# A change to a kernel

A Trainium2 kernel in raw Bass. Each change is traced through the code before it is run; then its result is given, and at the end why.

## The inputs

From the reference program:

~~~python
kernel_name = 'mk_gnn_resnorm_d2_gnn_r16_b51d02'
~~~

The reference program's inputs, by name, type and shape:

~~~text
x: float32 [6250, 32]
src: int32 [106250]
dst: int32 [106250]
edge_attr_3: float32 [106250, 3]
edge_weight: float32 [106250]
edge_weight1: float32 [106250, 1]
L0_gnn_Wl: float32 [3, 32, 256]
L0_gnn_bl: float32 [3, 256]
L0_gnn_Wr: float32 [3, 32, 256]
L0_gnn_br: float32 [3, 256]
L0_gnn_att: float32 [3, 8, 32]
L0_gnn_conv_bias: float32 [3, 32]
L0_gnn_bn_gamma: float32 [3, 32]
L0_gnn_bn_beta: float32 [3, 32]
L1_gnn_w1: float32 [1, 64]
L1_gnn_b1: float32 [64]
L1_gnn_w2: float32 [64, 384]
L1_gnn_b2: float32 [384]
~~~

## The kernel

This version passes the check below. Parts that the changes do not touch are left out, as marked.

~~~python
import itertools
from contextlib import ExitStack
from math import pi, sqrt
import concourse.bass as bass
import numpy as np
from concourse import mybir
P = 128
N, C, H, LAYERS, E = 6250, 32, 8, 3, 106250
BLOCKS = -(-N // P)
NB = 4 * -(-BLOCKS // 4)
PAIR = 2 * P
PAIRS = -(-E // PAIR)
ROWS = PAIRS + 1
S6 = 6
BODIES = 8
GS = S6 * BODIES
NBODIES = 2 * -(-(PAIRS + BLOCKS - 1) // (2 * S6))
GROUPS = -(-NBODIES // BODIES)
LASTB = NBODIES - (GROUPS - 1) * BODIES
NS = NBODIES * S6
NSP = -(-NS // P) * P
KQ = NSP // P
J = 3
CH = 16
CW = J * PAIR
C1 = C + 1
HC = H * C
AGG = H * C1 + H
ZW = HC + H
BIG = 1.0e30
NOWHERE = 8192
NSLOPE = 0.2
EPS = 1e-5
SELF = NB // 2
ZS = SELF + NS
QS = NS // J + SELF
AGGS = NS + GROUPS + 1
NUMBERS = NBODIES + 1
AHEAD = 8
WIDE = 8 + 8 * 5
ALU = mybir.AluOpType
ACT = mybir.ActivationFunctionType
AX = mybir.AxisListType
F32, BF16, I32 = mybir.dt.float32, mybir.dt.bfloat16, mybir.dt.int32
F32R = mybir.dt.float32r
def steps_of(l, g, i, s):
    return l * NS + (g * BODIES + i) * S6 + s
def pin(engine, count):
    return count if isinstance(count, int) else engine.snap(count)
def gatv2_program(nc, x, src, dst, edge_w, edge_v, Wl, bl, Wr, br, att, conv_bias, gamma, beta,
                  w1, b1, w2, b2, out):
    ctx = ExitStack()
    with ctx:
        def sb(name, shape, dt=F32):
            return ctx.enter_context(nc.sbuf_tensor(name, shape, dt))
        def sem(name):
            return ctx.enter_context(nc.semaphore(name))
        def dram(name, shape, dt=F32):
            return nc.dram_tensor(name, shape, dt, kind="Internal").ap()
# ... lines 60 to 93 left out
        xg = sb("xg", [P, S6, 2, P + C])
        xs = sb("xs", [P, 2, GS, 2, C1])
# ... lines 96 to 123 left out
        at = sb("at", [P, 2, 3 * HC])
# ... lines 125 to 129 left out
        psum = ctx.enter_context(nc.psum_tensor("psum", [P, 8, 512], F32))
        def z_ps(r, lo=0, hi=ZW):
            return psum[:, 2 * r:2 * r + 2, lo:hi]
        def sums_ps(r):
            return psum[:, 6 + r, 0:9 * C].rearrange("p (g t) -> p g t", t=9)
        def xt_ps(r):
            return psum[:, 4 + r, :]
        def agg_ps(r):
            return psum[:, 6 + r, 0:AGG]
        lt_ps = psum[:, 0:2, :].rearrange("p a b -> p (a b)")[:, 0:CW]
        def tp_ps(j):
            return psum[:, (2, 3, 7)[j], 0:PAIR]
        def carver(flat):
            at = [0]
            def carve(shape, dt=F32, parts=P):
                n = int(np.prod(shape))
                a = flat[0:parts, at[0]:at[0] + (n if dt != BF16 else n // 2)]
                at[0] += n if dt != BF16 else n // 2
                assert at[0] <= flat.shape[1], at
                a = a if dt == F32 else a.bitcast(dt)
                if len(shape) == 1:
                    return a
                names = "abcd"[:len(shape)]
                return a.rearrange(f"p ({' '.join(names)}) -> p {' '.join(names)}", **dict(zip(names, shape)))
            return carve
        in_acc = carver(acc[:].rearrange("p a b -> p (a b)"))
        in_xs = carver(xs[:].rearrange("p a b c d -> p (a b c d)"))
        LANE = ROWS * PAIR // P
        dsti = in_acc([LANE], I32)
# ... lines 159 to 193 left out
        HELD = 96
        feat = xg
        vec = in_l1([NSP, 2, 3])
        unit = in_l1([NS, 2, 5])
        norm = in_l1([2, NS, 2])
        acc1 = in_l1([NB, C])
        wide = xs[:].rearrange("p a b c d -> p (a b c d)")[:, 2560:2560 + NB * WIDE].rearrange("p (b c) -> p b c", b=NB)
        wb = at[0:64].rearrange("p a b -> p (a b)").rearrange("p (s e) -> p s e", s=S6)
        rp = in_l1([C])
        tq = in_l1([3, 6, 24])
# ... lines 204 to 209 left out
        w2e = lg[:].rearrange("p k c h -> p (k c h)")[:, 0:384]
        pb = xs[:].rearrange("p a b c d -> p (a b c d)")[:, 0:S6 * 768].rearrange("p (a e i x) -> p a e i x", a=S6, e=2, i=3)
        w2raw = xs[:].rearrange("p a b c d -> p (a b c d)")[0:65, 2048:2048 + 384]
        w1c = sb("w1c", [64, 2])
        kwins = [xp[:].rearrange("p a b c -> p (a b c)")[:, 0:CW + 2], u_flat[:, 0:CW + 2]]
# ... lines 215 to 221 left out
        s_seq = sem("s_seq")
        s_kw = sem("s_kw")
        s_tr = sem("s_tr")
        s_trc = sem("s_trc")
        s_win = [sem(f"s_win{k}") for k in range(2)]
        s_flag = sem("s_flag")
        s_flst = sem("s_flst")
        s_ready = sem("s_ready")
        gat = [sem(f"gat{s}") for s in range(S6)]
        drl = [sem(f"drl{h}") for h in range(2)]
        front_done = sem("front_done")
        xt_done = sem("xt_done")
        xs_done = sem("xs_done")
        z_done = sem("z_done")
        u_done = sem("u_done")
        r_done = sem("r_done")
        lin_done = sem("lin_done")
        oht_done = sem("oht_done")
        abs_done = sem("abs_done")
        relu_done = sem("relu_done")
        px_done = sem("px_done")
        pm_done = sem("pm_done")
        agg_done = sem("agg_done")
        acc_done = sem("acc_done")
        idx_done = sem("idx_done")
# ... lines 247 to 305 left out
        def blocks_from(engine, t, j, n):
            regs = [engine.alloc_register(f"block{next(names)}") for _ in range(n)]
            engine.load(regs, brow[0:1, t * 8 + j:t * 8 + j + n] if isinstance(t, int) else brow[0:1, bass.ds(t * 8 + j, n)])
            return [engine.snap(r, donate=True, min_val=0, max_val=BLOCKS - 1) for r in regs]
        block = ctx.enter_context(nc.Block())
# ... lines 311 to 313 left out
        WEIGHT_LOADS = 18
        COUNTS, BOUNDS, MASKS, STEPS, SEQUENCES, FIELDS = range(1, 7)
        @block.sync
        def _(sp):
# ... lines 318 to 341 left out
            sp.dma_start(firstb[:], bass.AP(tensor=dlocs.tensor, offset=0,
                                            ap=[[0, H], [GS * PAIR, GROUPS]]),
                         allow_slow_non_contiguous=True).then_inc(s_kw, 16)
            for g in range(GROUPS + 2):
                if g >= 2:
                    sp.wait_ge(s_flag, 2 * (g - 2) + 2)
                    sp.dma_start(flags[:, g - 2, :], fl[:]).then_inc(s_flst, 16)
                if g < GROUPS:
                    sp.dma_start(kwins[g % 2], bass.AP(tensor=keys.tensor, offset=g * GS * PAIR,
                                                       ap=[[CW, CH], [0, H], [1, CW + 2]])).then_inc(s_win[g % 2], 16)
            sp.wait_ge(s_ready, 1)
            sp.dma_start(v_edges, vedge.rearrange("p k u f -> p (k u f)")).then_inc(s_seq, 16)
            sp.wait_ge(s_seq, 96)
            sp.wait_ge(s_flst, 16 * GROUPS)
            def load_places(l, g, i):
                for half in range(2):
                    n = steps_of(l, g, i, 3 * half)
                    k0 = (g * BODIES + i) * S6 + 3 * half
                    sp.wait_ge(oht_done, AHEAD + n - 3)
                    sp.dma_start(dr[:, 3 * half:3 * half + 3, :].rearrange("p s e -> p (s e)"),
                                 dlocs[0, bass.ds(k0 * PAIR, 3 * PAIR)].partition_broadcast(P)).then_inc(drl[half], 16)
            with sp.Fori(0, LAYERS) as l:
                sp.wait_ge(hl_new, l + 1)
                for k, part in enumerate((hn[:], x_lo, xn[:])):
                    sp.dma_start(table.rearrange("(p b) c -> p b c", p=P)[:, :, k * C:(k + 1) * C], part[:, 0:BLOCKS, :]).then_inc(tab_new, 16)
                with sp.Fori(0, GROUPS - 1) as g:
                    with sp.Fori(0, BODIES) as i:
                        load_places(l, g, i)
                    sp.wait_ge(c_end, l * GROUPS + g + 1)
                    sp.dma_start(fl[:], flags[:, bass.ds(g, 1), :].rearrange("p o w -> p (o w)")).then_inc(fl_done, 16)
                with sp.Fori(0, LASTB) as i:
                    load_places(l, GROUPS - 1, i)
                sp.wait_ge(c_end, (l + 1) * GROUPS)
                sp.dma_start(fl[:], flags[:, GROUPS - 1, :]).then_inc(fl_done, 16)
            sp.wait_ge(x_new, LAYERS + 1)
            sp.wait_ge(acc_done, AHEAD + LAYERS * AGGS + 1)
            sp.dma_start(hn[:, 0:BLOCKS, :], x).then_inc(x0_in, 16)
            sp.dma_start(vec.rearrange("p k e f -> p (k e f)"), v_edges).then_inc(v_in, 16)
            sp.dma_start(w2raw[0:64], w2).then_inc(v_in, 16)
            sp.dma_start(w2raw[64:65], b2.rearrange("(o k) -> o k", o=1)).then_inc(v_in, 16)
            sp.dma_start(w1c[:, 0:1], w1.rearrange("o q -> q o")).then_inc(v_in, 16)
            sp.dma_start(w1c[:, 1:2], b1.rearrange("(q o) -> q o", o=1)).then_inc(v_in, 16)
            sp.wait_ge(x_new, LAYERS + 2)
            sp.dma_start(table1.rearrange("(p b) c -> p b c", p=P), wide[:, 0:BLOCKS, :]).then_inc(tab_new, 16)
            with sp.Fori(0, NS // S6) as i:
                for half in range(2):
                    k0 = i * S6 + 3 * half
                    sp.wait_ge(hid_done, AHEAD + k0 - 3)
                    sp.dma_start(wb[:, 3 * half:3 * half + 3, :].rearrange("p s e -> p (s e)"),
                                 w_rows[0, bass.ds(k0 * PAIR, 3 * PAIR)].partition_broadcast(64)).then_inc(wbl[half], 16)
            sp.wait_ge(x_new, LAYERS + 3)
            sp.dma_start(out, xn[:, 0:BLOCKS, :]).then_inc(s_out, 16)
            sp.wait_ge(s_out, 16)
        @block.gpsimd
        def _(pool):
# ... lines 397 to 402 left out
            nc.gpsimd.iota(part_i[:, 0:1], pattern=[[1, 1]], base=0, channel_multiplier=1).then_inc(s_iota, 1)
            nc.gpsimd.memset(xg[:], 0.0)
            pool.wait_ge(s_set, STEPS)
            for table_rows, to, done in ((src, srow, s_rows), (dst, drow, s_rows), (edge_w, wrow, s_rows2), (edge_v, vrow, s_rows2)):
                for q in range(KQ):
                    nc.gpsimd.indirect_dma_start(
                        out=to[:, q, :], out_offset=None, in_=table_rows,
                        in_offset=bass.IndirectOffsetOnAxis(ap=tci[:, q:q + 1], axis=0)).then_inc(done, 16)
            def then():
                pool.sem_inc(passed, 1)
            def numbers(k, half):
                rows = srci[:, bass.ds(k, S6), :] if not isinstance(k, int) else srci[:, k:k + S6, :]
                nc.gpsimd.tensor_copy(idx[:, half * S6:half * S6 + S6, :], rows).then_inc(idx_done, 1)
            def attention_body(l, i):
                k0 = i * 2 * S6
                z0 = pin(pool, l * ZS + k0)
                m0 = pin(pool, l * NS + k0)
                copied = pin(pool, l * NUMBERS + i * 2)
                for s in range(2 * S6):
                    pool.wait_ge(front_done, AHEAD + z0 + s + 1 - S6)
                    pool.wait_ge(xs_done, AHEAD + m0 + s + 1 - S6)
                    if s % S6 == 0:
                        pool.wait_ge(idx_done, AHEAD + copied + s // S6 + 1)
                    for t in range(2):
                        then()
                        nc.gpsimd.indirect_dma_start(
                            out=xg[:, s % S6, t, 2 * C:5 * C], out_offset=None, in_=table,
                            in_offset=bass.IndirectOffsetOnAxis(ap=idx[:, s, t:t + 1], axis=0)).then_inc(gat[s % S6], 16)
                    if s % S6 == S6 - 1:
                        numbers(k0 + s + 1, 1 - s // S6)
            def self_rows(l, m, block, r):
                pool.wait_ge(gb_done, AHEAD + l * SELF + m - 1)
                two = bass.ds(block, 2) if not isinstance(block, int) else slice(block, block + 2)
                nc.gpsimd.tensor_tensor(
                    xp[:, r].rearrange("p b (h c) -> p b h c", h=H),
                    xn[:, two, :].unsqueeze(2).to_broadcast([P, 2, H, C]),
                    gate[:, 3, two, :].unsqueeze(3).to_broadcast([P, 2, H, C]),
                    ALU.mult).then_inc(xp_done, 1)
            pool.sem_inc(idx_done, AHEAD)
            pool.sem_inc(xp_done, AHEAD)
            pool.wait_ge(s_seq, 96)
            pool.wait_ge(s_ready, 1)
            nc.gpsimd.memset(acc[:], 0.0).then_inc(acc_done, 1)
            with pool.Fori(0, LAYERS) as l:
                pool.wait_ge(x_new, l + 1)
                then()
                numbers(0, 0)
                pool.wait_ge(tab_new, 48 * (l + 1))
                then()
                attention_body(l, 0)
                with pool.Fori(1, NBODIES // 2) as i:
                    attention_body(l, i)
                pool.wait_ge(f_g, l + 1)
                then()
                for r in range(2):
                    self_rows(l, r, 2 * r, r)
                with pool.Fori(1, SELF // 2) as i:
                    for r in range(2):
                        self_rows(l, i * 2 + r, i * 4 + 2 * r, r)
# ... lines 462 to 464 left out
            def gather1(k, s):
                pool.wait_ge(pa_done, HELD + k + 1 - S6)
                pool.wait_ge(pb_done, HELD + k + 1 - S6)
                then()
                for e in range(2):
                    nc.gpsimd.indirect_dma_start(
                        out=feat[:, s, e, 8:8 + WIDE], out_offset=None, in_=table1,
                        in_offset=bass.IndirectOffsetOnAxis(ap=idx[:, s, e:e + 1], axis=0)).then_inc(gat[s], 16)
            def numbers1(k, half):
                nc.gpsimd.tensor_copy(idx[:, 3 * half:3 * half + 3, :], srci[:, bass.ds(k, 3), :]).then_inc(idx_done, 1)
            def cross(i, half, batch):
                for s in range(3 * half, 3 * half + 3):
                    pool.wait_ge(gat[s], 32 * LAYERS * NBODIES + 32 * i + 32)
                f5 = feat[:, 3 * half:3 * half + 3].rearrange("p s e f -> p (s e) f")[:, :, 16:56].rearrange("p n (i v) -> p n i v", i=5)
                unit5 = unit[:, bass.ds(i * S6 + 3 * half, 3)].rearrange("p s e i -> p (s e) i")
# ... lines 480 to 489 left out
            def gathers1(i, half, batch, before):
                k = i * S6 + 3 * half
                pool.wait_ge(idx_done, AHEAD + LAYERS * NUMBERS + batch + 1)
                gather1(k, 3 * half)
                if before is not None:
                    cross(*before)
                for s in range(1, 3):
                    gather1(k + s, 3 * half + s)
# ... lines 498 to 501 left out
            numbers1(3, 1)
            with pool.Fori(0, NBODIES - 1) as i:
                gathers1(i, 1, 2 * i + 1, (i, 0, 2 * i))
                numbers1(i * S6 + S6, 0)
                gathers1(i + 1, 0, 2 * i + 2, (i, 1, 2 * i + 1))
                numbers1(i * S6 + S6 + 3, 1)
            gathers1(NBODIES - 1, 1, 2 * NBODIES - 1, (NBODIES - 1, 0, 2 * NBODIES - 2))
            cross(NBODIES - 1, 1, 2 * NBODIES - 1)
        @block.tensor
        def _(pe):
# ... lines 512 to 522 left out
            for r in range(2 * KQ):
                q, e = r // 2, slice((r % 2) * P, (r % 2) * P + P)
                if r >= 2:
                    pe.wait_ge(s_trc, r - 1)
# ... lines 527 to 537 left out
            def front(zk, mk, s, gathered, b):
                r = s % 2
                pe.wait_ge(gat[s], gathered + 32)
                pe.wait_ge(xt_done, AHEAD + zk - 1)
                for e in range(2):
                    pe.transpose(xt_ps(r)[:, e * P:(e + 1) * P], xg[:, s, e, 0:P], ident[:])
                if isinstance(b, tuple):
                    b = blocks_from(pe, b[0], b[1], 1)[0]
# ... lines 546 to 563 left out
            def aggregate(m, added, s):
                r = s % 2
                pe.wait_ge(relu_done, AHEAD + m + 1)
                pe.wait_ge(pm_done, AHEAD + m + 1)
                pe.wait_ge(px_done, AHEAD + m + 1)
                pe.wait_ge(acc_done, AHEAD + added + 1)
                for e in range(2):
                    last = pe.matmul(agg_ps(r), oh[:, s % 3, e, :], px[:, s % 3, e, :], start=(e == 0), stop=(e == 1))
                last.then_inc(agg_done, 1)
            def pe_body(l, g, i, a, b, ends_group):
# ... lines 574 to 580 left out
                for s in range(S6):
# ... lines 582 to 585 left out
                    if a and (s + 2 < S6 or not ends_group):
                        zed(l, z0 + (s + 2), s % 2)
            def pe_group(l, g, a, b, n=BODIES):
                with pe.Fori(0, n - 1) as i:
                    pe_body(l, g, i, a, b, False)
                pe_body(l, g, n - 1, a, b, True)
            def early_fronts(l, g, steps):
                for s in steps:
                    front(l * ZS + g * GS + s, l * NS + g * GS + s, s, (l * NBODIES + g * BODIES) * 32, (g * BODIES, 2 + s))
            def pe_maxima(l, g, more):
                q = l * GROUPS + g
                pe.wait_ge(r_done, AHEAD + l * ZS + ((g + 1) * GS if more else NS))
                for k in range(2 * J):
                    last = pe.transpose(lt_ps[:, k * P:(k + 1) * P], lg[:, k].rearrange("p c h -> p (c h)"), ident[:])
# ... lines 600 to 623 left out
            def self_front(l, m, r):
                pe.wait_ge(xw_done, AHEAD + l * SELF + m + 1)
                pe.wait_ge(xt_done, AHEAD + l * ZS + NS + m - 1)
                for e in range(2):
                    last = pe.transpose(xt_ps(r)[:, e * P:(e + 1) * P], xw[:, r, e, :], ident[:])
                last.then_inc(front_done, 1)
            def transposed_sums(l, m, r):
                pe.wait_ge(gb_done, AHEAD + l * SELF + m + 1)
                pe.wait_ge(at_done, AHEAD + l * SELF + m - 1)
                for e in range(2):
                    for j in range(2):
                        last = pe.transpose(psum[:, 2 * r, e * HC + j * P:e * HC + (j + 1) * P], gb[:, r, e, j * P:(j + 1) * P], ident[:])
                last.then_inc(gt_done, 1)
            def layer_output(l, m, r):
                pe.wait_ge(at_done, AHEAD + l * SELF + m + 1)
                pe.wait_ge(h_done, AHEAD + l * SELF + m - 1)
                for e in range(2):
                    for j in range(2):
                        last = pe.matmul(psum[:, 4 + r, e * C:(e + 1) * C], at[:, r, e * HC + j * P:e * HC + (j + 1) * P],
                                         wn[:, bass.ds(l, 1), j, :].rearrange("p o c -> p (o c)"),
                                         start=(j == 0), stop=(j == 1))
                last.then_inc(o_done, 1)
            with pe.Fori(0, LAYERS) as l:
                pe.wait_ge(x4_new, l + 1)
                early_fronts(l, 0, (0, 1, 2, 3))
                for s in range(2):
                    zed(l, l * ZS + s, s)
                pe_group(l, 0, True, False)
                with pe.Fori(1, GROUPS - 1) as g:
                    pe_maxima(l, g - 1, True)
                    pe_group(l, g, True, True)
                pe_maxima(l, GROUPS - 2, True)
                pe_group(l, GROUPS - 1, True, True, LASTB)
                for i in range(LASTB, BODIES):
                    pe_body(l, GROUPS - 1, i, False, True, True)
                pe_maxima(l, GROUPS - 1, False)
                pe_group(l, GROUPS, False, True, LASTB)
                for r in range(2):
                    self_front(l, r, r)
                with pe.Fori(0, SELF // 2 - 1) as i:
                    for r in range(2):
                        zed(l, l * ZS + NS + i * 2 + r, r)
                    for r in range(2):
                        self_front(l, i * 2 + 2 + r, r)
                for r in range(2):
                    zed(l, l * ZS + NS + SELF - 2 + r, r)
                transposed_sums(l, 0, 0)
                with pe.Fori(0, SELF // 2 - 1) as i:
                    for r in range(2):
                        transposed_sums(l, i * 2 + r + 1, 1 - r)
# ... lines 674 to 683 left out
            def radial(k, r):
                pe.wait_ge(hid_done, AHEAD + k + 1)
                pe.wait_ge(pa_done, HELD + k - 1)
                pe.wait_ge(pb_done, HELD + k - 1)
                for e in range(2):
                    rows = hid[:, r, e * P:(e + 1) * P]
                    last = pe.matmul(psum[:, 2 * r + e, 0:HC + P], rows, w2e[:], start=True, stop=True)
                last.then_inc(rr_done, 1)
# ... lines 692 to 707 left out
            for s in range(3):
                radial(s + 1, (s + 1) % 2)
            with pe.Fori(0, NS // S6 - 1) as i:
                for s in range(3):
                    radial(i * S6 + 3 + s + 1, s % 2)
# ... lines 713 to 715 left out
                    sum_messages(i * S6 + 3 + s, 3 + s, 2 * i + 1)
            for s in range(3):
                if s < 2:
                    radial(NS - 3 + s + 1, s % 2)
                sum_messages(NS - S6 + s, s, NS // 3 - 2)
            for s in range(3):
                sum_messages(NS - 3 + s, 3 + s, NS // 3 - 1)
        @block.scalar
        def _(act):
            op = nc.scalar
            act.sem_inc(xt_done, AHEAD)
            act.sem_inc(lin_done, AHEAD)
            act.sem_inc(xs_done, AHEAD)
            act.sem_inc(pm_done, AHEAD)
            act.sem_inc(abs_done, AHEAD)
            act.sem_inc(relu_done, AHEAD)
            act.sem_inc(xw_done, AHEAD)
            act.sem_inc(at_done, AHEAD)
            act.wait_ge(s_ready, 2)
            def one_hot(m, k, r):
                act.wait_ge(agg_done, AHEAD + m - 2)
                act.wait_ge(relu_done, AHEAD + m)
                for e in range(2):
                    last = op.activation(dist[:, e, :], iota_f[:], ACT.Abs,
                                         bias=ndloc[:, bass.ds(k, 1), e])
                last.then_inc(abs_done, 1)
                act.wait_ge(abs_done, AHEAD + m + 1)
                op.activation(oh[:, r], dist[:], ACT.Relu, bias=1.0, scale=-1.0).then_inc(relu_done, 1)
            def keep(zk, s):
                r = s % 2
                act.wait_ge(front_done, AHEAD + zk + 1)
                act.wait_ge(z_done, AHEAD + zk - 1)
                op.copy(xt[:, r, :].bitcast(F32R), xt_ps(r)[:, 0:PAIR]).then_inc(xt_done, 1)
            def keep_rows(ring, s):
                op.copy(xs[:].rearrange("p g s q c -> p (g s) q c")[:, bass.ds(ring, 1) if not isinstance(ring, int) else slice(ring, ring + 1), :, 0:C].rearrange("p o q c -> p (o q) c"),
                        xg[:, s % S6, :, P:P + C]).then_inc(xs_done, 1)
            def linear(zn, r):
                act.wait_ge(u_done, AHEAD + zn + 1)
                op.copy(u[:, r, :, :, C], z_ps(r, HC, ZW)).then_inc(lin_done, 1)
            def weights_of(m, k, i, s):
                c, j = i * 2 + s // J, s % J
                one_hot(m, k, s % 3)
                op.copy(px[:, s % 3, :, H * C1:AGG],
                        mg[:, 2 * j:2 * j + 2, bass.ds(c, 1), :].rearrange("p e o h -> p e (o h)")).then_inc(pm_done, 1)
            def act_body(l, g, i, a, b, ends_group, ends_b=None):
                k0 = pin(act, (g * BODIES + i) * S6)
                z0 = pin(act, l * ZS + k0)
                m0 = pin(act, l * NS + k0 - GS)
                ring = pin(act, g % 2 * GS + i * S6) if a else None
                for s in range(S6):
                    if a:
                        linear(z0 + s, s % 2)
                    if b and (s + 1 < S6 or not (ends_group if ends_b is None else ends_b)):
                        weights_of(m0 + (s + 1), k0 + (s + 1 - GS), i, s + 1)
                    if a and (s + 3 < S6 or not ends_group):
                        keep(z0 + (s + 3), s + 3)
                        keep_rows(ring + (s + 3), s + 3)
            def act_group(l, g, a, b, n=BODIES, more_b=0):
                if a:
                    keep(l * ZS + g * GS + 2, 2)
                    keep_rows(g % 2 * GS + 2, 2)
                if b:
                    weights_of(l * NS + (g - 1) * GS, (g - 1) * GS, 0, 0)
                with act.Fori(0, n - 1) as i:
                    act_body(l, g, i, a, b, False)
                act_body(l, g, n - 1, a, b, True, more_b == 0)
                for i in range(n, n + more_b):
                    act_body(l, g, i, False, b, False, i == n + more_b - 1)
            def act_maxima(l, g, more):
                q = l * GROUPS + g
                if more:
                    for s in range(2):
                        keep(l * ZS + (g + 1) * GS + s, s)
                        keep_rows((g + 1) % 2 * GS + s, s)
                act.wait_ge(c_fx, q + 1)
                op.activation(fix[:, 2:3], fix[:, 1:2], ACT.Exp).then_inc(c_fe, 1)
                for j in range(J):
                    act.wait_ge(c_sub, q * J + j + 1)
                    op.activation(pg[:, 2 * j:2 * j + 2], lg[:, 2 * j:2 * j + 2], ACT.Exp).then_inc(c_pg, 1)
                act.wait_ge(c_mg, (q + 1) * J)
            def self_rows(l, m, r):
                act.wait_ge(front_done, AHEAD + l * ZS + NS + m - 1)
                pair = bass.ds(m * 2, 2) if not isinstance(m, int) else slice(m * 2, m * 2 + 2)
                twice = xw[:, r].rearrange("p e (q t c) -> p t e q c", q=2, t=2)
                op.copy(twice[:, 0], hn[:, pair, :].unsqueeze(2).to_broadcast([P, 2, 2, C]))
                op.copy(twice[:, 1], x_lo[:, pair, :].unsqueeze(2).to_broadcast([P, 2, 2, C])).then_inc(xw_done, 1)
            def self_keep(l, m, r):
                act.wait_ge(front_done, AHEAD + l * ZS + NS + m + 1)
                act.wait_ge(z_done, AHEAD + l * ZS + NS + m - 1)
                op.copy(xt[:, r, :].bitcast(F32R), xt_ps(r)[:, 0:PAIR]).then_inc(xt_done, 1)
            with act.Fori(0, LAYERS) as l:
                act.wait_ge(x_new, l + 1)
                for s in range(2):
                    keep(l * ZS + s, s)
                    keep_rows(s, s)
                act_group(l, 0, True, False)
                with act.Fori(1, GROUPS - 1) as g:
                    act_maxima(l, g - 1, True)
                    act_group(l, g, True, True)
                act_maxima(l, GROUPS - 2, True)
                act_group(l, GROUPS - 1, True, True, LASTB, BODIES - LASTB)
                act_maxima(l, GROUPS - 1, False)
                act_group(l, GROUPS, False, True, LASTB)
                for r in range(2):
                    self_rows(l, r, r)
                with act.Fori(0, SELF // 2 - 1) as i:
                    for r in range(2):
                        self_keep(l, i * 2 + r, r)
                    for r in range(2):
                        self_rows(l, i * 2 + 2 + r, r)
                    for r in range(2):
                        linear(l * ZS + NS + i * 2 + r, r)
                for r in range(2):
                    self_keep(l, SELF - 2 + r, r)
                for r in range(2):
                    linear(l * ZS + NS + SELF - 2 + r, r)
                act.wait_ge(f_exp, l + 1)
                op.activation(gate[:, 0:2], gate[:, 0:2], ACT.Exp).then_inc(f_gate, 1)
                with act.Fori(0, SELF // 2) as i:
                    for r in range(2):
                        m = l * SELF + i * 2 + r
                        act.wait_ge(gt_done, AHEAD + m + 1)
                        act.wait_ge(o_done, AHEAD + m - 1)
                        op.copy(at[:, r, 0:2 * HC], psum[:, 2 * r, 0:2 * HC]).then_inc(at_done, 1)
                act.wait_ge(n_var, l + 1)
                op.activation(hsum[:, 2, :], hsum[:, 2, :], ACT.Sqrt).then_inc(n_sqrt, 1)
# ... lines 842 to 848 left out
            def hidden(k, s, t):
                act.wait_ge(wbl[s // 3], 16 * t + 16)
                act.wait_ge(rr_done, AHEAD + k - 1)
                op.activation(hid[0:64, s % 2, :], wb[:, s, :], ACT.Relu, bias=w1c[:, 1:2], scale=w1c[:, 0:1]).then_inc(hid_done, 1)
            def one_hot1(k, r):
                act.wait_ge(ag1_done, AHEAD + k - 1)
                act.wait_ge(oh1_done, AHEAD + k)
                for e in range(2):
                    last = op.activation(dist[:, e, :], iota_f[:], ACT.Abs, bias=ndloc[:, bass.ds(k, 1), e])
                last.then_inc(abs1_done, 1)
                act.wait_ge(abs1_done, AHEAD + k + 1)
                op.activation(oh[:, r], dist[:], ACT.Relu, bias=1.0, scale=-1.0).then_inc(oh1_done, 1)
            def vectors(i, half, batch):
                for s in range(3 * half, 3 * half + 3):
                    act.wait_ge(gat[s], 32 * LAYERS * NBODIES + 32 * i + 32)
                act.wait_ge(pb_done, HELD + i * S6 + 3 * half - 3)
                op.copy(gq[:, half, :, :, 0:8], feat[:, 3 * half:3 * half + 3, :, 16:40].rearrange("p s e (i v) -> p (s e) i v", i=3)).then_inc(fq_done, 1)
            def act_step(i, s, batch, starts, ends):
                k = i * S6 + s
                if not ends or s + 2 < S6:
                    hidden(k + 2, (s + 2) % S6, i + (s + 2) // S6)
                if not starts or s >= 2:
                    one_hot1(k - 2, s % 2)
                if s % 3 == 1 and (not ends or s < 3):
                    vectors(i + (s + 2) // S6, (s // 3 + 1) % 2, batch + 1)
            hidden(0, 0, 0)
            hidden(1, 1, 0)
            vectors(0, 0, 0)
            for s in range(S6):
                act_step(0, s, s // 3, True, False)
            with act.Fori(1, NS // S6 - 1) as i:
                for s in range(S6):
                    act_step(i, s, 2 * i + s // 3, False, False)
            for s in range(S6):
                act_step(NS // S6 - 1, s, NS // 3 - 2 + s // 3, False, True)
            for k in (NS - 2, NS - 1):
                one_hot1(k, k % 2)
# ... lines 886 to 888 left out
        def _(v):
            op = nc.vector
            def seq(instruction):
                v.drain()
                return instruction
# ... lines 894 to 1001 left out
            for k in range(2 * KQ):
                q, e = k // 2, k % 2
                n = slice(q * P, q * P + P)
                v.wait_ge(s_tr, k + 1)
                three = psum[:, 4 + 2 * e, :]
# ... lines 1007 to 1012 left out
            for g in range(GROUPS):
# ... lines 1014 to 1025 left out
                v.sem_inc(s_flag, 1)
            op.memset(xs[:, :, :, :, C:C1], 1.0)
            op.memset(xw[:], 0.0)
            op.memset(carry[:], -BIG)
# ... lines 1030 to 1042 left out
            def one_hot_t(loaded, zk, s):
                v.wait_ge(drl[s // 3 % 2], loaded + 16 * (s // S6) + 16)
                v.wait_ge(front_done, AHEAD + zk + 1 - S6)
                op.tensor_scalar(oht[:, s % S6, :], dr[:, s % S6, :], iota_p[:, 0:1], None, ALU.is_equal).then_inc(oht_done, 1)
            def weighted(l, zn, r):
                v.wait_ge(z_done, AHEAD + zn + 1)
                v.wait_ge(r_done, AHEAD + zn - 1)
                op.scalar_tensor_tensor(
                    u[:, r, :, :, 0:C], z_ps(r, 0, HC).rearrange("p e (h c) -> p e h c", h=H), 0.0,
                    atts[:, bass.ds(l, 1), :].rearrange("p o (h c) -> p o h c", h=H).to_broadcast([P, 2, H, C]),
                    ALU.max, ALU.mult).then_inc(u_done, 1)
            def over_channels(zn, r, to):
                v.wait_ge(u_done, AHEAD + zn + 1)
                v.wait_ge(lin_done, AHEAD + zn + 1)
                op.tensor_reduce(to, u[:, r], AX.X, ALU.add).then_inc(r_done, 1)
            def logits_at(c, j):
                return lg[:, 2 * j:2 * j + 2, bass.ds(c, 1) if not isinstance(c, int) else slice(c, c + 1), :].rearrange("p e o h -> p e (o h)")
            def weigh_rows(m, ring, i, s):
                r, c, j = s % 3, i * 2 + s // J, s % J
                v.wait_ge(xs_done, AHEAD + m + 1)
                v.wait_ge(agg_done, AHEAD + m - 2)
                rows = xs[:].rearrange("p g s q c -> p (g s) q c")[:, bass.ds(ring + s, 1), :, :].rearrange("p o e c -> p (o e) c")
                op.tensor_tensor(
                    px[:, r, :, 0:H * C1].rearrange("p e (h c) -> p e h c", h=H),
                    rows.unsqueeze(2).to_broadcast([P, 2, H, C1]),
                    pg[:, 2 * j:2 * j + 2, bass.ds(c, 1), :].rearrange("p e o h -> p e (o h)").unsqueeze(3).to_broadcast([P, 2, H, C1]),
                    ALU.mult).then_inc(px_done, 1)
            def add_sums(m, added, r, b):
                v.wait_ge(agg_done, AHEAD + m + 1)
                v.wait_ge(acc_done, AHEAD + added + 2)
                sums = acc[:, bass.ds(b, 1), :].rearrange("p o a -> p (o a)")
                op.tensor_tensor(sums, sums, agg_ps(r), ALU.add).then_inc(acc_done, 1)
            def dve_body(l, g, i, a, b, starts_group, ends_group):
                k0 = (g * BODIES + i) * S6
                z0 = pin(v, l * ZS + k0) if a else None
                loaded = pin(v, (l * NBODIES + g * BODIES + i) * 16) if a else None
                if b:
                    m0 = pin(v, l * NS + k0 - GS)
                    added = pin(v, l * AGGS + g - 1 + k0 - GS)
                    ring = pin(v, (l * GROUPS + g - 1) % 2 * GS + i * S6)
                for s in range(S6):
                    if a:
                        weighted(l, z0 + s, s % 2)
                    if b:
                        weigh_rows(m0 + s, ring, i, s)
                    if b and s == 0:
                        at_blocks = blocks_from(v, (g - 1) * BODIES + i, 0, S6)
                    if a:
                        over_channels(z0 + s, s % 2, logits_at(i * 2 + s // J, s % J))
                    if b and (s > 1 or not starts_group):
                        add_sums(m0 + (s - 2), added + (s - 2), s % 2, at_blocks[s])
                    if a and (s + 5 < S6 or not ends_group):
                        one_hot_t(loaded, z0 + (s + 5), s + 5)
            def dve_group(l, g, a, b, n=BODIES):
                dve_body(l, g, 0, a, b, True, False)
                with v.Fori(1, n - 1) as i:
                    dve_body(l, g, i, a, b, False, False)
                dve_body(l, g, n - 1, a, b, False, True)
                if a and b:
                    for i in range(n, BODIES):
                        dve_body(l, g, i, False, True, False, True)
                if b:
                    t = min(g * BODIES, NBODIES) if isinstance(g, int) else g * BODIES
                    last = blocks_from(v, t, 0, 2)
                    for s in range(2):
                        add_sums(l * NS + t * S6 - 2 + s, l * AGGS + g - 1 + t * S6 - 2 + s, s, last[s])
            def early_places(l, g, steps):
                for s in steps:
                    one_hot_t((l * NBODIES + g * BODIES) * 16, l * ZS + g * GS + s, s)
            open_f, open_b = fl[:, CW + 1:2 * CW + 1], fl[:, 2 * CW + 1:3 * CW + 1]
            def running(l, g):
                q = l * GROUPS + g
                v.wait_ge(fl_done, 16 * q + 16)
                op.tensor_scalar(ends[:, 2, :], mask_c[:], open_f[:, CW - 1:CW], None, ALU.mult)
                op.tensor_scalar(ends[:, 3, :], mask_c[:], open_b[:, 0:1], None, ALU.mult)
                v.wait_ge(c_lt, q + 1)
                op.tensor_tensor_scan(run_f, fl[:, 0:CW], lt_ps, -BIG, ALU.add, ALU.max)
                op.tensor_tensor_scan(run_b[:, ::-1], fl[:, 1:CW + 1][:, ::-1], lt_ps[:, ::-1], -BIG, ALU.add, ALU.max)
            def maxima(l, g, more):
# ... lines 1122 to 1143 left out
                op.scalar_tensor_tensor(run_f, open_f, carried[:, 0:1], run_f, ALU.add, ALU.max)
                b = blocks_from(v, g * BODIES, 2, 1)[0]
                seq(None)
                seq(op.scalar_tensor_tensor(run_f, open_b, carried[:, 1:2], run_f, ALU.add, ALU.max))
# ... lines 1148 to 1161 left out
                for j in range(J):
                    lasts = laste[:, bass.ds(g * GS, GS), :].rearrange("p (c j) e -> p j e c", j=J)[:, j]
                    op.tensor_tensor(mg[:, 2 * j:2 * j + 2], tp_ps(j).rearrange("p (e c h) -> p e c h", e=2, c=CH),
                                     lasts.unsqueeze(3).to_broadcast([P, 2, CH, H]), ALU.mult).then_inc(c_mg, 1)
# ... lines 1166 to 1168 left out
                seq(op.tensor_scalar(fixn[:], psum[:, 6, 0:H], 1.0, None, ALU.add))
                v.wait_ge(acc_done, AHEAD + l * AGGS + 1 + g * (GS + 1))
                sums = acc[:, bass.ds(b, 1), 0:H * C1].rearrange("p o (h c) -> p (o h) c", h=H)
                op.tensor_tensor(sums, sums, fixn[:].unsqueeze(2).to_broadcast([P, H, C1]), ALU.mult).then_inc(acc_done, 1)
# ... lines 1173 to 1177 left out
            def blocks(m):
                return bass.ds(m * 2, 2) if not isinstance(m, int) else slice(m * 2, m * 2 + 2)
            def normalized(l, m, r):
                out_g = gb[:, r].rearrange("p b (h c) -> p b h c", h=H)
                v.wait_ge(gt_done, AHEAD + l * SELF + m - 1)
                seq(op.tensor_tensor(out_g, acc[:, blocks(m), 0:H * C1].rearrange("p b (h c) -> p b h c", h=H)[:, :, :, 0:C],
                                     gate[:, 2, blocks(m), :].unsqueeze(3).to_broadcast([P, 2, H, C]), ALU.mult))
                v.wait_ge(xp_done, AHEAD + l * SELF + m + 1)
                op.tensor_tensor(out_g, out_g, xp[:, r].rearrange("p b (h c) -> p b h c", h=H), ALU.add).then_inc(gb_done, 1)
            def residuals(l, i):
                v.wait_ge(o_done, AHEAD + l * SELF + i * 2 + 2)
                here = hn[:, bass.ds(i * 4, 4), :] if not isinstance(i, int) else hn[:, i * 4:i * 4 + 4, :]
                rows = xn[:, bass.ds(i * 4, 4), :] if not isinstance(i, int) else xn[:, i * 4:i * 4 + 4, :]
                seq(op.scalar_tensor_tensor(here.rearrange("p (r b) c -> p r (b c)", r=2), psum[:, 4:6, 0:2 * C], 1.0 / H,
                                            cb2[:, bass.ds(l, 1), :].to_broadcast([P, 2, 2 * C]), ALU.mult, ALU.add))
                seq(op.scalar_tensor_tensor(here, here, slope[:, bass.ds(l, 1)], here, ALU.mult, ALU.max))
                op.tensor_tensor(here, here, rows, ALU.add).then_inc(h_done, 2)
            with v.Fori(0, LAYERS) as l:
# ... lines 1196 to 1222 left out
                v.wait_ge(acc_done, AHEAD + (l + 1) * AGGS)
                v.wait_ge(r_done, AHEAD + (l + 1) * ZS)
                sums = acc[:, :, 0:H * C1].rearrange("p b (h c) -> p b h c", h=H)
                den, top = sums[:, :, :, C], acc[:, :, H * C1:AGG]
# ... lines 1227 to 1328 left out
            def prepare(i, half, batch):
                for s in range(3 * half, 3 * half + 3):
                    v.wait_ge(gat[s], 32 * LAYERS * NBODIES + 32 * i + 32)
                f5 = feat[:, 3 * half:3 * half + 3].rearrange("p s e f -> p (s e) f")[:, :, 16:56].rearrange("p n (i v) -> p n i v", i=5)
                unit5 = unit[:, bass.ds(i * S6 + 3 * half, 3)].rearrange("p s e i -> p (s e) i")
                v.wait_ge(dt_done, HELD + batch)
                op.tensor_tensor(tq[:, 0].rearrange("p n (i v) -> p n i v", i=3), f5[:, :, 0:3],
                                 unit5[:, :, 0:3].unsqueeze(3).to_broadcast([P, 6, 3, 8]), ALU.mult).then_inc(dm_done, 1)
            def scalar_product(i, half, batch):
                v.wait_ge(pa_done, HELD + i * S6 + 3 * half - 3)
                v.wait_ge(dm_done, HELD + batch + 1)
                op.tensor_reduce(feat[:, 3 * half:3 * half + 3].rearrange("p s e f -> p (s e) f")[:, :, 0:8],
                                 tq[:, 0].rearrange("p n (i v) -> p n v i", i=3), AX.X, ALU.add).then_inc(dt_done, 1)
            def block_of(k):
                t, j = k
                return blocks_from(v, t, 2 + j if j < S6 - 2 else j - (S6 - 2) + 8, 1)[0]
# ... lines 1345 to 1372 left out
            def messages(k, half, batch):
                v.wait_ge(pr_done, HELD + k + 3)
                op.tensor_tensor(msg[:, half, :, 0:24].rearrange("p n (i u) -> p n i u", u=8),
                                 msg[:, half, :, 32:40].unsqueeze(2).to_broadcast([P, 6, 3, 8]),
                                 unit[:, bass.ds(k, 3)].rearrange("p s e i -> p (s e) i")[:, :, 0:3].unsqueeze(3).to_broadcast([P, 6, 3, 8]),
                                 ALU.mult).then_inc(msg_done, 1)
            def sum_inputs(k, s):
                v.wait_ge(ag1_done, AHEAD + k + 1)
                v.wait_ge(ad_done, HELD + k)
                op.tensor_reduce(rp, sums_ps(s % 2), AX.X, ALU.add).then_inc(rp_done, 1)
            def add_messages(k, b):
                v.wait_ge(rp_done, HELD + k + 1)
                sums = acc1[:, bass.ds(b, 1), :].rearrange("p o c -> p (o c)")
                op.tensor_tensor(sums, sums, rp, ALU.add).then_inc(ad_done, 1)
            def two_batches(i, starts):
                k = i * S6
                for s in range(3):
                    products(k + 3 + s, 3 + s, 2 * i + 1, k + s, None if starts and s == 0 else k + s - 1,
                             (i + 1, 0, 2 * i + 2) if s == 2 else None, (i, s - 1) if s else (i - 1, S6 - 1))
                messages(k + 3, 1, 2 * i + 1)
                for s in range(3):
                    products(k + 6 + s, s, 2 * i + 2, k + 3 + s, k + 2 + s,
                             (i + 1, 1, 2 * i + 3) if s == 2 else None, (i, 2 + s))
                messages(k + 6, 0, 2 * i + 2)
# ... lines 1397 to 1417 left out
_INS = ['x', 'src', 'dst', 'edge_weight', 'edge_attr_3', 'L0_gnn_Wl', 'L0_gnn_bl', 'L0_gnn_Wr', 'L0_gnn_br',
        'L0_gnn_att', 'L0_gnn_conv_bias', 'L0_gnn_bn_gamma', 'L0_gnn_bn_beta',
        'L1_gnn_w1', 'L1_gnn_b1', 'L1_gnn_w2', 'L1_gnn_b2']
def kernel(**inputs):
# ... lines 1422 to 1425 left out
    for name in _INS:
# ... lines 1427 to 1435 left out
        args.append(nc.dram_tensor(name, a.shape, mybir.dt.from_np(a.dtype), kind="ExternalInput").ap())
    args.append(nc.dram_tensor("out", (P, BLOCKS, C), F32, kind="ExternalOutput").ap())
# ... lines 1438 to 1442 left out
~~~

## The check

Each version is built for the chip and then run in the instruction-level simulator with its race detector on. The run must end, and the outputs must be finite and agree with the reference within bounds. A version can fail by a data race, a semaphore race, a deadlock, NaN or inf, wrong values, a read of memory that it has not written, or a refusal by the build. The simulator fills memory that was never written with NaN and refuses most reads of bytes that still belong to an earlier tile. The race detector takes semaphore waits and drains, with what follows from them, as order. Queue order serves between TensorE's matmuls and transposes, except in the row-tile case below; on another engine it does not order a compute instruction's write after an earlier compute instruction's read, whatever the distance. It also counts as data races, when nothing orders them, two engines on one PSUM bank and 32-partition quadrant, reads included; two matmuls from different row tiles of one tiling mode into one bank and quadrant; and two Pool instructions in which different Q7 cores both read or both write the same 16 partitions, the cores being counted from each operand's start partition. A wait on an engine's compute instruction covers its earlier compute instructions. Most reads of SBUF or PSUM bytes last written under another tensor's name are refused, padding included.

## Change 1, to the kernel above

~~~diff
--- before.py
+++ after.py
@@ -353,24 +353,36 @@
             sp.dma_start(v_edges, vedge.rearrange("p k u f -> p (k u f)")).then_inc(s_seq, 16)
             sp.wait_ge(s_seq, 96)
             sp.wait_ge(s_flst, 16 * GROUPS)
-            def load_places(l, g, i):
+            rowsets = xs[:].rearrange("p g s q c -> p (g s) q c")
+            def keep_rows(at, body, half):
+                for s in range(3 * half, 3 * half + 3):
+                    sp.wait_ge(gat[s], body * 32 + 32)
+                sp.dma_start(rowsets[:, bass.ds(at, 3) if not isinstance(at, int) else slice(at, at + 3), :, 0:C],
+                             xg[:, 3 * half:3 * half + 3, :, P:P + C]).then_inc(xs_done, 16)
+            def load_places(l, g, i, starts=False):
                 for half in range(2):
                     n = steps_of(l, g, i, 3 * half)
                     k0 = (g * BODIES + i) * S6 + 3 * half
                     sp.wait_ge(oht_done, AHEAD + n - 3)
                     sp.dma_start(dr[:, 3 * half:3 * half + 3, :].rearrange("p s e -> p (s e)"),
                                  dlocs[0, bass.ds(k0 * PAIR, 3 * PAIR)].partition_broadcast(P)).then_inc(drl[half], 16)
+                    if half or not starts:
+                        at = (k0 + (2 * GS - 3)) % (2 * GS)
+                        keep_rows(at, l * NBODIES + g * BODIES + i - (1 - half), 1 - half)
             with sp.Fori(0, LAYERS) as l:
                 sp.wait_ge(hl_new, l + 1)
                 for k, part in enumerate((hn[:], x_lo, xn[:])):
                     sp.dma_start(table.rearrange("(p b) c -> p b c", p=P)[:, :, k * C:(k + 1) * C], part[:, 0:BLOCKS, :]).then_inc(tab_new, 16)
+                load_places(l, 0, 0, True)
                 with sp.Fori(0, GROUPS - 1) as g:
-                    with sp.Fori(0, BODIES) as i:
-                        load_places(l, g, i)
+                    with sp.Fori(0, BODIES - 1) as i:
+                        load_places(l, g, i + 1)
                     sp.wait_ge(c_end, l * GROUPS + g + 1)
                     sp.dma_start(fl[:], flags[:, bass.ds(g, 1), :].rearrange("p o w -> p (o w)")).then_inc(fl_done, 16)
-                with sp.Fori(0, LASTB) as i:
-                    load_places(l, GROUPS - 1, i)
+                    load_places(l, g + 1, 0)
+                with sp.Fori(0, LASTB - 1) as i:
+                    load_places(l, GROUPS - 1, i + 1)
+                keep_rows((NS - 3) % (2 * GS), (l + 1) * NBODIES - 1, 1)
                 sp.wait_ge(c_end, (l + 1) * GROUPS)
                 sp.dma_start(fl[:], flags[:, GROUPS - 1, :]).then_inc(fl_done, 16)
             sp.wait_ge(x_new, LAYERS + 1)
@@ -416,11 +428,12 @@
             def attention_body(l, i):
                 k0 = i * 2 * S6
                 z0 = pin(pool, l * ZS + k0)
-                m0 = pin(pool, l * NS + k0)
+                m0 = pin(pool, (l * 2 * NBODIES + i * 4) * 16)
                 copied = pin(pool, l * NUMBERS + i * 2)
                 for s in range(2 * S6):
                     pool.wait_ge(front_done, AHEAD + z0 + s + 1 - S6)
-                    pool.wait_ge(xs_done, AHEAD + m0 + s + 1 - S6)
+                    if s % 3 == 0:
+                        pool.wait_ge(xs_done, 32 + m0 + 16 * (s // 3 + 1) - 32)
                     if s % S6 == 0:
                         pool.wait_ge(idx_done, AHEAD + copied + s // S6 + 1)
                     for t in range(2):
@@ -438,6 +451,7 @@
                     xn[:, two, :].unsqueeze(2).to_broadcast([P, 2, H, C]),
                     gate[:, 3, two, :].unsqueeze(3).to_broadcast([P, 2, H, C]),
                     ALU.mult).then_inc(xp_done, 1)
+            pool.sem_inc(xs_done, 32)
             pool.sem_inc(idx_done, AHEAD)
             pool.sem_inc(xp_done, AHEAD)
             pool.wait_ge(s_seq, 96)
@@ -725,7 +739,6 @@
             op = nc.scalar
             act.sem_inc(xt_done, AHEAD)
             act.sem_inc(lin_done, AHEAD)
-            act.sem_inc(xs_done, AHEAD)
             act.sem_inc(pm_done, AHEAD)
             act.sem_inc(abs_done, AHEAD)
             act.sem_inc(relu_done, AHEAD)
@@ -746,9 +759,6 @@
                 act.wait_ge(front_done, AHEAD + zk + 1)
                 act.wait_ge(z_done, AHEAD + zk - 1)
                 op.copy(xt[:, r, :].bitcast(F32R), xt_ps(r)[:, 0:PAIR]).then_inc(xt_done, 1)
-            def keep_rows(ring, s):
-                op.copy(xs[:].rearrange("p g s q c -> p (g s) q c")[:, bass.ds(ring, 1) if not isinstance(ring, int) else slice(ring, ring + 1), :, 0:C].rearrange("p o q c -> p (o q) c"),
-                        xg[:, s % S6, :, P:P + C]).then_inc(xs_done, 1)
             def linear(zn, r):
                 act.wait_ge(u_done, AHEAD + zn + 1)
                 op.copy(u[:, r, :, :, C], z_ps(r, HC, ZW)).then_inc(lin_done, 1)
@@ -761,7 +771,6 @@
                 k0 = pin(act, (g * BODIES + i) * S6)
                 z0 = pin(act, l * ZS + k0)
                 m0 = pin(act, l * NS + k0 - GS)
-                ring = pin(act, g % 2 * GS + i * S6) if a else None
                 for s in range(S6):
                     if a:
                         linear(z0 + s, s % 2)
@@ -769,11 +778,9 @@
                         weights_of(m0 + (s + 1), k0 + (s + 1 - GS), i, s + 1)
                     if a and (s + 3 < S6 or not ends_group):
                         keep(z0 + (s + 3), s + 3)
-                        keep_rows(ring + (s + 3), s + 3)
             def act_group(l, g, a, b, n=BODIES, more_b=0):
                 if a:
                     keep(l * ZS + g * GS + 2, 2)
-                    keep_rows(g % 2 * GS + 2, 2)
                 if b:
                     weights_of(l * NS + (g - 1) * GS, (g - 1) * GS, 0, 0)
                 with act.Fori(0, n - 1) as i:
@@ -784,9 +791,8 @@
             def act_maxima(l, g, more):
                 q = l * GROUPS + g
                 if more:
-                    for s in range(2):
-                        keep(l * ZS + (g + 1) * GS + s, s)
-                        keep_rows((g + 1) % 2 * GS + s, s)
+                    keep(l * ZS + (g + 1) * GS, 0)
+                    keep(l * ZS + (g + 1) * GS + 1, 1)
                 act.wait_ge(c_fx, q + 1)
                 op.activation(fix[:, 2:3], fix[:, 1:2], ACT.Exp).then_inc(c_fe, 1)
                 for j in range(J):
@@ -805,9 +811,8 @@
                 op.copy(xt[:, r, :].bitcast(F32R), xt_ps(r)[:, 0:PAIR]).then_inc(xt_done, 1)
             with act.Fori(0, LAYERS) as l:
                 act.wait_ge(x_new, l + 1)
-                for s in range(2):
-                    keep(l * ZS + s, s)
-                    keep_rows(s, s)
+                keep(l * ZS, 0)
+                keep(l * ZS + 1, 1)
                 act_group(l, 0, True, False)
                 with act.Fori(1, GROUPS - 1) as g:
                     act_maxima(l, g - 1, True)
@@ -1057,9 +1062,9 @@
                 op.tensor_reduce(to, u[:, r], AX.X, ALU.add).then_inc(r_done, 1)
             def logits_at(c, j):
                 return lg[:, 2 * j:2 * j + 2, bass.ds(c, 1) if not isinstance(c, int) else slice(c, c + 1), :].rearrange("p e o h -> p e (o h)")
-            def weigh_rows(m, ring, i, s):
+            def weigh_rows(m, copied, ring, i, s):
                 r, c, j = s % 3, i * 2 + s // J, s % J
-                v.wait_ge(xs_done, AHEAD + m + 1)
+                v.wait_ge(xs_done, copied + 16 * (s // 3) + 48)
                 v.wait_ge(agg_done, AHEAD + m - 2)
                 rows = xs[:].rearrange("p g s q c -> p (g s) q c")[:, bass.ds(ring + s, 1), :, :].rearrange("p o e c -> p (o e) c")
                 op.tensor_tensor(
@@ -1079,12 +1084,13 @@
                 if b:
                     m0 = pin(v, l * NS + k0 - GS)
                     added = pin(v, l * AGGS + g - 1 + k0 - GS)
+                    copied = pin(v, (l * NBODIES + (g - 1) * BODIES + i) * 32)
                     ring = pin(v, (l * GROUPS + g - 1) % 2 * GS + i * S6)
                 for s in range(S6):
                     if a:
                         weighted(l, z0 + s, s % 2)
                     if b:
-                        weigh_rows(m0 + s, ring, i, s)
+                        weigh_rows(m0 + s, copied, ring, i, s)
                     if b and s == 0:
                         at_blocks = blocks_from(v, (g - 1) * BODIES + i, 0, S6)
                     if a:
~~~

### Trace

1. Hunks in order.
 - sync: adds `keep_rows(at, body, half)`, a DMA from `xg` to `xs` that waits on `gat[s]` and adds 16 to `xs_done`. `load_places` issues it one half late, and the loops are peeled to match.
 - gpsimd: the `xs_done` wait moves to every third step, in units of 16. The semaphore is seeded with 32 from this engine.
 - scalar: the `AHEAD` seed, `keep_rows`, `ring` and the calls are removed.
 - vector: `weigh_rows` waits for `copied + 16 * (s // 3) + 48`.

2. Constants. PAIRS = 416, BLOCKS = 49, NBODIES = 2*39 = 78, GROUPS = 10, LASTB = 6, NS = 468, GS = 48. The ring holds 96 steps. Each layer now has 156 copies; number them q = 2*body + half across the layers.

3. Do SP's trips issue every copy once, at the right place?
 - `load_places(l, 0, 0, True)`: half 0 skips. Half 1 has k0 = 3, at = (3+93)%96 = 0, body 0, half 0.
 - Next call, i+1 = 1: half 0 has k0 = 6, at = 3, body 0, half 1. Half 1 has k0 = 9, at = 6, body 1, half 0.
 - Middle, g+1 = 1, i = 0: k0 = 48 gives at = 45, body 7, half 1.
 - Last: the closing call has at = 465%96 = 81, body 77, half 1. Group 9 starts at ring 48 and its step 33 is 81.
 All 156 are issued, and the positions equal the old `g % 2 * GS + i * S6`.

4. Operands. Both sides are fp32 in SBUF, [P, 3, 2, 32]. Steps of 66 and 33 in `xs`, and 320 and 160 in `xg`, stay inside the partition, and the last dim is 32 contiguous elements. Column C is left at the 1.0 of `op.memset(xs[...], 1.0)`. A plain DMA on SP is legal. The true `at` is always a multiple of 3, at most 93, so `ds(at, 3)` stays within 96 rows. How the builder bounds a `%` expression is not printed, so nothing rests on it.

5. Ring reuse: can a copy overwrite rows that the vector engine still reads? Group g reuses group g-2's slots, which are read in `dve_group(g-1)`. The copy of group g, body 0, half 0 follows `sp.wait_ge(oht_done, AHEAD + n - 3)` with n = 48g+3 within the layer, so every one-hot of group g-1 is done. The last of those is made in its body 7, after the reads in body 0. Slots 45-47 are copied after one-hots of group g, and so after body 7 of `dve_group(g-1)` has read them. These are completions that SP waits for, and they cover earlier vector instructions, so there is no overwrite here.

6. Deadlock: group g's final half is copied only after `sp.wait_ge(c_end, l * GROUPS + g + 1)`. Gathers of the next body's second half need that copy, and `early_fronts` with step 3 could need those gathers. `running(l, g)` waits `fl_done >= 16*q+16`, which SP posts after the same `c_end` value, so that value precedes `running` of group g. By then SP goes on to `load_places(l, g + 1, 0)`, whose first `oht_done` wait is for one-hots of group g's own steps. The exact `c_end` increment is in the omitted part of `maxima`. The printed lines show no cycle.

7. Thresholds on gpsimd. The wait for group q is `32 + m0 + 16 * (s // 3 + 1) - 32` = 16(q+1). With the seed of 32 it asks for 16(q-1) from copies, meaning copies 0 to q-2 finished. q=0: 16, q=1: 32, both met by the seed; q=2: 48, meant as copy 0; q=155: 2496, meant as copies 0 to 153. The three slots of group q were last read by copy q-2, so the arithmetic names the right one. On vector, 48+16q asks for copies 0 to q, also right as a sum. The largest total is 32 + 3*156*16 = 7520.

8. Seed. `pool.sem_inc(xs_done, 32)` precedes all gathers on that queue; SP's first copy waits for `gat[0..2]`, so the seed has landed before any copy's increment. That order closes it, though the semaphore is not zero at its first DMA use, as the Trainium skill's DMA page asks.

9. Can the 16s of two copies be mixed? All copies use the single `xs_done`. Copy q is issued once its three `gat` waits pass. Those gathers were issued after the gpsimd wait meant for copy q-2. Nothing in that chain mentions copy q-1.
 - Start: gathers 0 and 1 both pass on the seed alone. SP issues copy 0 after `gat[0..2]` reach 32. It then goes to `load_places(l, 0, 1)`: waits `oht_done`, issues a `dr` load, waits `gat[3..5]`, and issues copy 1.
 - Does that `oht_done` wait cover copy 0? It is for n = 6, AHEAD+3. One-hots depend on `drl` and `front_done`; fronts depend on `gat` and `xt_done`. For group 0 no `weigh_rows` runs, so vector waits on no copy either. It does not cover it.
 - So copies 0 and 1 may be in flight together. The gpsimd wait for q=2 is `xs_done >= 48`, that is 16 beyond the seed. Eight increments from each copy meet it, or fifteen from copy 1 and one from copy 0.
 The suspicion holds. The Trainium skill's DMA page says a DMA's 16 is up to sixteen engines finishing independently, that completion is not FIFO per issuing engine, and that two DMAs in flight sharing one semaphore can satisfy the wait for the first with increments of the second. Its advice is one semaphore per in-flight slot.

10. Might another wait close it? The gpsimd `front_done` wait for step s-6 only shows that PE read columns 0 to P of `xg`; the copy reads P to P+C. SP has no wait on `xs_done` at all. The old code had in-order ACT copies adding 1 each, so its count named one copy; sixteenfold increments by DMA lose that. `drl[half]` and `gat[s]`, by contrast, are split per slot.

11. Consequence. When the mixed count passes, `indirect_dma_start(out=xg[:, s % S6, t, 2 * C:5 * C], ...)` writes columns 64 to 159, overlapping 128 to 159 that copy q-2 may still read. So the same hole is a possible data race on `xg`. At vector the wait comes a group later, when later gathers may already have depended on copies well beyond the one it names, so that site is less exposed.

12. Removed ACT lines: the deleted copies carried no waits of their own; `keep` retains its `front_done` and `z_done` waits. No other printed wait uses the old `xs_done` units. The tail reuse of `xs` follows vector's last `weigh_rows`, which needs the full total of 156 copies per layer.

13. Weighing: positions, counts, ring reuse and operands come out right. The fault is the shared `xs_done` with copies q-1 and q unordered between issue and completion, first reachable at the `xs_done >= 48` wait of body 1. A wait that different increments can meet is expected to be reported as a semaphore race, ahead of the resulting overwrite of `xg`, which needs unlucky timing. The remaining doubts are whether the detector sees those two copies as unordered, and the builder's handling of `%` bounds.

Verdict before the run: it fails with a semaphore race (chance of passing: 17 in 100).

### Result

The version failed with a semaphore race.

~~~text
SemaphoreRace: SP (I-201) increments semaphore 126:xs_done from 48 to 64 and is not ordered after Pool (I-616)'s wait for it >= 48, which can be met by SP (I-149) (incremented it to 48) and also by this update: on hardware the wait may pass after either.
~~~

## Trying a fix

Step 9 found this: I-149 and I-201 are SP's copies 0 and 1, I-616 is Pool's `xs_done` wait for 48 before body 1. Copies two apart are chained through Pool's wait and `gat`, so one semaphore per half suffices; the vector wait in `weigh_rows` is rescaled to match.

~~~diff
--- before.py
+++ after.py
@@ -233,4 +233,5 @@
         xt_done = sem("xt_done")
         xs_done = sem("xs_done")
+        xs_half = [xs_done, sem("xs_done1")]
         z_done = sem("z_done")
         u_done = sem("u_done")
@@ -359,5 +360,5 @@
                     sp.wait_ge(gat[s], body * 32 + 32)
                 sp.dma_start(rowsets[:, bass.ds(at, 3) if not isinstance(at, int) else slice(at, at + 3), :, 0:C],
-                             xg[:, 3 * half:3 * half + 3, :, P:P + C]).then_inc(xs_done, 16)
+                             xg[:, 3 * half:3 * half + 3, :, P:P + C]).then_inc(xs_half[half], 16)
             def load_places(l, g, i, starts=False):
                 for half in range(2):
@@ -429,10 +430,10 @@
                 k0 = i * 2 * S6
                 z0 = pin(pool, l * ZS + k0)
-                m0 = pin(pool, (l * 2 * NBODIES + i * 4) * 16)
+                m0 = pin(pool, (l * NBODIES + i * 2) * 16)
                 copied = pin(pool, l * NUMBERS + i * 2)
                 for s in range(2 * S6):
                     pool.wait_ge(front_done, AHEAD + z0 + s + 1 - S6)
                     if s % 3 == 0:
-                        pool.wait_ge(xs_done, 32 + m0 + 16 * (s // 3 + 1) - 32)
+                        pool.wait_ge(xs_half[s // 3 % 2], m0 + 16 * (s // S6) + 16)
                     if s % S6 == 0:
                         pool.wait_ge(idx_done, AHEAD + copied + s // S6 + 1)
@@ -452,5 +453,6 @@
                     gate[:, 3, two, :].unsqueeze(3).to_broadcast([P, 2, H, C]),
                     ALU.mult).then_inc(xp_done, 1)
-            pool.sem_inc(xs_done, 32)
+            for half in range(2):
+                pool.sem_inc(xs_half[half], 16)
             pool.sem_inc(idx_done, AHEAD)
             pool.sem_inc(xp_done, AHEAD)
@@ -1065,5 +1067,5 @@
             def weigh_rows(m, copied, ring, i, s):
                 r, c, j = s % 3, i * 2 + s // J, s % J
-                v.wait_ge(xs_done, copied + 16 * (s // 3) + 48)
+                v.wait_ge(xs_half[s // 3], copied + 32)
                 v.wait_ge(agg_done, AHEAD + m - 2)
                 rows = xs[:].rearrange("p g s q c -> p (g s) q c")[:, bass.ds(ring + s, 1), :, :].rearrange("p o e c -> p (o e) c")
@@ -1085,5 +1087,5 @@
                     m0 = pin(v, l * NS + k0 - GS)
                     added = pin(v, l * AGGS + g - 1 + k0 - GS)
-                    copied = pin(v, (l * NBODIES + (g - 1) * BODIES + i) * 32)
+                    copied = pin(v, (l * NBODIES + (g - 1) * BODIES + i) * 16)
                     ring = pin(v, (l * GROUPS + g - 1) % 2 * GS + i * S6)
                 for s in range(S6):
~~~

With body B counted across layers, Pool waits for 16 + 16B, the seed plus this half's B earlier copies, and vector for 32 + 16B. The next copy on a semaphore follows a gather that waited for the previous one, so no other increment can fill a count. Each total is 16 + 234 * 16 = 3760. One more semaphore is used. A ring fault hidden by the early stop remains possible. Chance of passing: 82 in 100.

The patched version passed the check.

The run confirms that a semaphore per half, with the rescaled waits on gpsimd and vector, passes the check; the patched version was not run on a chip. The patch cures the fault: copies of opposite halves may still be in flight together, at the price of one more semaphore. The message names Pool's wait alone, so no run tested the vector hunk by itself. Both semaphores are still seeded with 16 before their first DMA use.

## Why change 1 failed

The rule is that a wait for one DMA's total is safe only if every increment it does not count is ordered after the wait, or after the increments that it counts. Two DMAs in flight together on one semaphore break it for the earlier one's total; the DMA page of the Trainium skill advises one semaphore per in-flight slot. Before the change, in-order ACT copies added 1 each, so a count named one copy.

A chip could be harmed: the engines finish independently, so a mixed count can pass while the first copy still reads columns of `xg` that the next gather overwrites (not run).

The trace in hindsight. Steps 9 and 10 decided it, and their finding holds. One example in step 9 is wrong for a chip: fifteen increments from copy 1 and one from copy 0 cannot make up the 16. Both copies span 128 partitions and so use the same sixteen engines, and on each engine copy 1's increment lands only after copy 0's. Eight from each remains possible, with copy 0 unfinished on the other eight engines. Step 8 says that the seed precedes all gathers on the Pool queue; it precedes those that add to `gat`, while the set-up gathers into `srow`, `drow`, `wrow` and `vrow` come before it. Step 7's largest total and its threshold for q=155 hold as sums.

Step 6 rested partly on the left-out part of `maxima`, and step 4 left the builder's bound of `%` open. The patched version keeps both unchanged, so its pass settles them for the check. The detector does treat the two copies as unordered, the doubt in step 13. The possible overwrite of `xg` in step 11 goes with the split semaphore.

To carry over. When per-step engine copies become DMAs, check whether two of them can be in flight on one semaphore: a wait for the earlier one's total is then open to the later one's increments. Give each in-flight slot its own semaphore, or order the later DMA after that wait or after the earlier one's completion. A wait for the sum of all that is in flight, as with the two gathers on each `gat[s]`, is not open to this.
